# A change to a kernel

A Trainium2 kernel in raw Bass. Each change is traced through the code before it is run; then its result is given, and at the end why.

## The inputs

From the reference program:

~~~python
kernel_name = 'mk_flamingo_gated_d1_seqx_r4_4a05f3'
~~~

The reference program's inputs, by name, type and shape:

~~~text
x: float32 [16, 100, 256]
ctx_1024: float32 [16, 361, 256]
g_xattn: float32 [1]
g_ffn: float32 [1]
L0_xattn_Wq: float32 [256, 256]
L0_xattn_bq: float32 [256]
L0_xattn_Wk: float32 [256, 256]
L0_xattn_bk: float32 [256]
L0_xattn_Wv: float32 [256, 256]
L0_xattn_bv: float32 [256]
L0_xattn_Wh: float32 [256, 256]
L0_xattn_bh: float32 [256]
L0_ffn_norm_w: float32 [256]
L0_ffn_w1: float32 [1024, 256]
L0_ffn_w3: float32 [1024, 256]
L0_ffn_w2: float32 [256, 1024]
L0_ffn_gate_w: float32 [8, 256]
L0_ffn_a1: float32 [8, 16, 256]
L0_ffn_b1: float32 [8, 1024, 16]
L0_ffn_a3: float32 [8, 16, 256]
L0_ffn_b3: float32 [8, 1024, 16]
L0_ffn_a2: float32 [8, 16, 1024]
L0_ffn_b2: float32 [8, 256, 16]
~~~

## The kernel

This version passes the check below. Parts that the changes do not touch are left out, as marked.

~~~python
from contextlib import ExitStack
import concourse.bass as bass
from concourse import mybir
ALU = mybir.AluOpType
ACT = mybir.ActivationFunctionType
F32 = mybir.dt.float32
F32R = mybir.dt.float32r
U32 = mybir.dt.uint32
I32 = mybir.dt.int32
AX = mybir.AxisListType
B, S, D = 16, 100, 256
T, TP = 361, 362
H, DH = 16, 16
KT = D // 128
NQ = 4
T0 = [0, 121, 241]
TW = [121, 120, 120]
NT = len(T0)
UN = NQ * NT
VW = DH + 1
CS = 4 * S
NC = B // 4
# ... lines 23 to 28 stand in the diff
def program(nc, x, ctxT, g_x, g_f, wqT, bq, wkT, bk, wvT, bv, whT, bh,
            norm_w, w1T, w3T, w2T, agT, b1T, b3T, a2T, b2T, out):
    es = ExitStack()
    with es:
        sb = lambda n, s, d=F32: es.enter_context(nc.sbuf_tensor(n, s, d))
        sem = lambda n: es.enter_context(nc.semaphore(n))
        o_dram = nc.dram_tensor("o_dram", [B, H * S, DH], F32, kind="Internal").ap()
        v_dram = nc.dram_tensor("v_dram", [H * S, DH], F32, kind="Internal").ap()
        q_dram = nc.dram_tensor("q_dram", [2, 128, NC, 4 * KT * S], F32, kind="Internal").ap()
        xs = sb("xs", [S, B, D])
        ident = sb("ident", [128, 128])
# ... lines 40 to 46 left out
        nw = sb("nw", [128, KT])
        gf = sb("gf", [128, 1])
        tgf = sb("tgf", [128, 1])
# ... lines 50 to 54 left out
        erow_i = sb("erow_i", [128, 1], I32)
        erow_s = sb("erow_s", [128, 1], I32)
        erow = sb("erow", [128, 1])
        warm_s = sb("warm_s", [S, 1])
        warm_e = sb("warm_e", [S, 1])
        lg = sb("lg", [S, 4, E_])
# ... lines 61 to 65 left out
        tx = sb("tx", [S, 4, D])
        with ExitStack() as early:
            sb0 = lambda n, s, d=F32: early.enter_context(nc.sbuf_tensor(n, s, d))
            wq = sb0("wq", [128, KT, D])
            xn = sb0("xn", [S, 8, D])
            xnT = sb0("xnT", [128, KT, B * S])
            qn = sb0("qn", [128, 2, 2, 4, KT, S], F32R)
        shapes = (("w1", [128, KT, F]), ("w3", [128, KT, F]), ("b1s", [ER, F]), ("b3s", [ER, F]), ("a2", [128, FT, ER]),
                  ("ag", [128, KT, E_ + 2 * ER]), ("w2", [128, FT, D]))
# ... lines 75 to 79 left out
        agx = sb("agx", [128, 2, KT, E_ + 2 * ER], F32R)
        w2l = sb("w2l", shapes[6][1], F32R)
        b2s = sb("b2s", [ER, D])
        mid = ExitStack()
        sba = lambda n, s, d=F32: mid.enter_context(nc.sbuf_tensor(n, s, d))
        wst = sba("wst", [128, 2, KT, D])
        wkv = sba("wkv", [128, 2, 2, KT, D], F32R)
# ... lines 87 to 96 left out
        pt = sba("pt", [121, UN, CS])
        wh = sba("wh", [128, KT, D])
        bqs = sba("bqs", [128, KT])
        bks = sba("bks", [128, KT])
        bhs = sba("bhs", [S, D])
        tbh = sba("tbh", [S, D])
# ... lines 103 to 107 left out
        xr = sba("xr", [S, D])
# ... lines 109 to 111 left out
        w2h = sb("w2h", [128, FT, D], F32R)
# ... lines 113 to 115 left out
        uTh = sb("uTh", [ER, 2, CS], F32R)
        uTl = sb("uTl", [ER, 2, CS], F32R)
        wbT[0] = sb("wbT0", [128, 2, CS])
        sil = sb("sil", [128, 2, CS])
        uth[0] = sb("uth0", [ER, 4, CS], F32R)
        utl[0] = sb("utl0", [ER, 4, CS], F32R)
        mk[0] = sb("mk0", [ER, 2, CS])
        md = sb("md", [ER, CS])
# ... lines 124 to 128 left out
        awsl = sb("awsl", [128, 2, CS], F32R)
        tth[1] = sb("tth1", [128, KT, CS], F32R)
        ttl[1] = sb("ttl1", [128, KT, CS], F32R)
        with ExitStack() as half:
            zt = half.enter_context(nc.sbuf_tensor("zt", [ER, 2, CS], F32))
        fo = sb("fo", [128, 2, CS])
# ... lines 135 to 140 stand in the diff
        pS, pT, pO, pP = ps[0:2], ps[2:5], ps[5], ps[6:8]
        pY, pU, pZ = ps[0:2], ps[2:4], ps[4:6]
        later = NC - 1
        bG = [ps[6]] + [ps[6]] * later
        bU = [(ps[1], ps[0])] + [(ps[7], ps[6])] * later
        bI = [(ps[6], ps[1])] + [(ps[6], ps[7])] * later
        bW = [ps[0]] + [ps[6]] * later
        pX = [(ps[6], ps[6])] + [ps[6:8]] * later
        row_bank = lambda b, half: ps[0] if (b, half) == (B - 1, 1) else pP[(1, 0)[half]]
        LAST = NC * FT - 1
        TERMS = ((0, 0), (1, 0), (0, 1))
        up_w, up_b = ((w1h, w1l), (w3h, w3l)), ((b1h, b1l), (b3h, b3l))
        lo_half, hi_half = slice(0, F // 2), slice(F // 2, F)
        lo_f, hi_f = slice(0, FT // 2), slice(FT // 2, FT)
        pieces = [(ag[:], agx[:, 0], agx[:, 1])]
        for cs, fs in ((lo_half, lo_f), (hi_half, hi_f)):
            pieces += [(w1[:, :, cs], w1h[:, :, cs], w1l[:, :, cs]), (w3[:, :, cs], w3h[:, :, cs], w3l[:, :, cs]),
                       (b1s[:, cs], b1h[:, cs], b1l[:, cs]), (b3s[:, cs], b3h[:, cs], b3l[:, cs]),
                       (a2[:, fs], a2h[:, fs], a2l[:, fs]), (w2[:, fs], w2h[:, fs], w2l[:, fs])]
# ... lines 160 to 168 stand in the diff
        klst = [[sem(f"s_klst{i}_{g}") for g in range(4)] for i in range(3)]
        q_first = sem("s_q_first")
        x_half = sem("s_x_half")
        ones_in = sem("s_ones_in")
        qs0 = sem("s_qs0")
        qst = [sem(f"s_qst{i}") for i in range(3)]
        x_in = [sem(f"s_x_in{i}") for i in range(NC)]
# ... lines 176 to 181 left out
        def wait(eng, name, value):
            s = m[name] if isinstance(name, str) else name
            if isinstance(value, int) and value <= 0:
                return
            eng.wait_ge(s, value)
# ... lines 187 to 194 left out
        def _(sp):
# ... lines 196 to 212 left out
            def body(i):
                if i == -2:
                    for hl in range(2):
                        sp.wait_ge(m[("q_h", "q_l")[hl]], KT)
                        sp.dma_start(q_dram[hl, :, 0, 0:KT * S], qn[:, 0, hl, 0].rearrange("p j s -> p (j s)").bitcast(F32)).then_inc(q_first, 16)
# ... lines 218 to 229 left out
                    for hl in range(2):
                        sp.dma_start(q_dram[hl, :, 0, KT * S:], qn[:, 0, hl, 1:].rearrange("p b j s -> p (b j s)").bitcast(F32)).then_inc(q_out[0], 16)
                if i == -1:
                    sp.wait_ge(m["q_l"], 3 * KT)
                    for hl in range(2):
                        sp.dma_start(q_dram[hl, :, 1, :], qn[:, 1, hl].rearrange("p b j s -> p (b j s)").bitcast(F32)).then_inc(q_out[1], 16)
# ... lines 236 to 242 left out
                if has_k(i) and i >= 0:
                    wait(sp, "pe_st", i * UN)
# ... lines 245 to 262 left out
            for i in STEPS:
                body(i)
                if i == B - 2:
                    for dst, src in second_halves:
                        sp.dma_start(dst, src).then_inc(m["fw2_in"], 16)
            for b in range(0, B, 2):
                sp.wait_ge(m["f_out"], b // 2 + 1)
                sp.dma_start(out[b:b + 2].rearrange("b s d -> s b d"), xs[:, b:b + 2, :]).then_inc(m["done"], 16)
            sp.wait_ge(m["done"], 16 * (B // 2))
        @block.gpsimd
        def _(pool):
            nc.gpsimd.memset(ident[:], 0.0).then_inc(m["ident_ok"], 1)
# ... lines 275 to 281 stand in the diff
                pool.wait_ge(m["wkv_h"], w + 1)
                nc.gpsimd.tensor_tensor(wkv[:, w, 1], wst[:, w], wkv[:, w, 0].bitcast(F32), ALU.subtract).then_inc(m["wkv_l"], 1)
            def ctx_low(b):
                if b == 1:
                    pool.wait_ge(m["ctx_ha"], 1)
                else:
                    pool.wait_ge(m["ctx_h"], b if b else 1)
                nc.gpsimd.tensor_tensor(cth[:, b % 2, 1], craw[:, b % 2], cth[:, b % 2, 0].bitcast(F32), ALU.subtract).then_inc(m["ctx_l"], 1)
            def q_load(b, row, hl):
                src = q_dram[hl].rearrange("(g o p) c s -> o p g c s", g=4, o=2)[:, :, :, b // 4, b % 4 * KT * S:(b % 4 + 1) * KT * S]
# ... lines 292 to 302 left out
            late = ((w1[:, :, lo_half], w1T[:, :, lo_half]), (w3[:, :, lo_half], w3T[:, :, lo_half]), (w2[:, lo_f], w2T[:, lo_f]),
                    (b1s[:, lo_half], b1T[:, lo_half]), (b3s[:, lo_half], b3T[:, lo_half]), (a2[:, lo_f], a2T[:, lo_f]), (ag[:], agT), (b2s[:], b2T))
            def late_load(n):
# ... lines 306 to 309 left out
                pool.dma_start(dst, src).then_inc(m["fw_in"], 16)
# ... lines 311 to 322 left out
            def body(i):
# ... lines 324 to 327 left out
                if i >= -1 and has_k(i):
                    wait(pool, "pe_st", i * UN)
# ... lines 330 to 333 left out
                if 2 <= i < B:
                    pool.wait_ge(m["xn_ok"], B - 2)
                    pool.wait_ge(m["tbh_ok"], 1)
                    for b in range(i - 2, B if i == B - 1 else i - 1):
                        nc.gpsimd.tensor_tensor(xs[:, b, :], xs[:, b, :], tbh[:], ALU.add).then_inc(m["xb_ok"], 1)
                if i >= 0 and has_k(i):
                    wait(pool, "pe_st", i * UN)
# ... lines 341 to 346 left out
                if i == -1:
                    pool.dma_start(bhs[:], spread(bh.rearrange("(o d) -> o d", o=1), 0, S)).then_inc(m["sm_in"], 16)
                    pool.dma_start(gx[:], spread(g_x.rearrange("(o d) -> o d", o=1), 0, 128)).then_inc(m["sm_in"], 16)
                    pool.dma_start(gf[:], spread(g_f.rearrange("(o d) -> o d", o=1), 0, 128)).then_inc(m["sm_in"], 16)
                    pool.dma_start(nw[:], norm_w).then_inc(m["sm_in"], 16)
            def w_low(p):
                whole_w, high, low = pieces[p]
                pool.wait_ge(m["a_w"], p + 1)
                nc.gpsimd.tensor_tensor(low, whole_w, high.bitcast(F32), ALU.subtract).then_inc(m["p_w"], 1)
            def second(n):
                pool.wait_ge(m["d_mk"], 2 * n + 2)
                nc.gpsimd.tensor_tensor(md[:], mk[n % 2][:, 1], mk[n % 2][:, 0], ALU.subtract).then_inc(m["p_md"], 1)
# ... lines 359 to 366 left out
            def slot_low(g, slot):
                pool.wait_ge(m["a_awh"], 2 * g + slot + 1)
                nc.gpsimd.tensor_tensor(awl[:, g % 2, slot], hb[:, slot], awh[:, g % 2, slot].bitcast(F32), ALU.subtract).then_inc(m["p_awl"], 1)
            def sum_low(g):
                pool.wait_ge(m["a_sh"], g + 1)
                nc.gpsimd.tensor_tensor(awsl[:, g % 2], aws[:], awsh[:, g % 2].bitcast(F32), ALU.subtract).then_inc(m["p_sl"], 1)
# ... lines 373 to 386 left out
            for g in range(NC * FT):
                c, f = g // FT, g % FT
                if c + 1 < NC and f == 6:
# ... lines 390 to 394 left out
                if c + 1 < NC:
# ... lines 396 to 400 left out
        def _(act):
# ... lines 402 to 407 left out
            def high_w(w):
                wait(act, ("wk_in", "wv_in")[w], (32, 16)[w])
                nc.scalar.activation(wkv[:, w, 0], wst[:, w], ACT.Copy).then_inc(m["wkv_h"], 1)
            def ctx_high():
                act.wait_ge(ctx_in[1], 16)
                act.wait_ge(m["craw_ok"], 1)
                nc.scalar.activation(cth[:, 1, 0], craw[:, 1], ACT.Copy).then_inc(m["ctx_ha"], 1)
            def ctx_high_of(b):
                act.wait_ge(ctx_sw[b % 2], 16 * (b // 2))
                act.wait_ge(m["pe_v"], NT * (b - 1))
                nc.scalar.activation(cth[:, b % 2, 0], craw[:, b % 2], ACT.Copy).then_inc(m["ctx_h"], 1)
            def turned(n):
                act.wait_ge(m["xnT_t"], n + 1)
                nc.scalar.activation(xnT[:, :, 2 * n * S:2 * (n + 1) * S].rearrange("p k (b s) -> p b k s", b=2),
                                     (pT[2], pO)[n % 2][:, 0:2 * KT * S].rearrange("p (b k s) -> p b k s", b=2, k=KT),
                                     ACT.Copy).then_inc(m["xnT_ok"], 1)
# ... lines 424 to 429 left out
            def q_store(c):
                act.wait_ge(m["q_l"], c * KT + 2 * KT)
                for hl in range(2):
                    act.dma_start(q_dram[hl, :, c, :], qn[:, c % 2, hl].rearrange("p b j s -> p (b j s)").bitcast(F32)).then_inc(q_out[c % 2], 16)
# ... lines 434 to 440 left out
            def v_out(b, t):
                bank = (pS[0], pS[1], pT[2])[t] if b == 0 else pP[1] if b == 1 and t == 1 else pP[0]
                act.wait_ge(m["pe_v"], NT * b + t + 1)
                nc.scalar.activation(va[0:TW[t], b % 3, t, :, 0:DH],
                                     bank[0:TW[t], 0:D].rearrange("p (h d) -> p h d", h=H),
                                     ACT.Copy).then_inc(m["act_v"], 1)
            def row_out(b, half):
                row_copy(b, half)
                row_send(b, half)
            def row_copy(b, half):
                act.wait_ge(m["pe_cT"], 2 * b + half + 1)
                wait(act, ("cr_a", "cr_b")[half], 16 * b)
                nc.scalar.activation(crow[:, half, :], row_bank(b, half)[0:H // 2, 0:S], ACT.Copy).then_inc(m["act_c"], 1)
            def row_send(b, half):
                act.wait_ge(m["act_c"], 2 * b + half + 1)
                act.dma_start(QS[b % 3][96:97, 2 * half:2 * half + 2, :, :, :].rearrange("o a b c d -> o (a b c d)").bitcast(F32),
                              crow[:, half, :].bitcast(F32)).then_inc(m[("cr_a", "cr_b")[half]], 16)
            def expo(b, u):
                n = b * UN + u
                t = u % NT
                act.wait_ge(m["pe_st"], n + 1)
                wait(act, "pe_pv", n - UN + 1)
# ... lines 463 to 515 left out
            def w_high(p):
                whole_w, high, low = pieces[p]
                if p == 0:
                    act.wait_ge(m["fw_in"], 8 * 16)
                    act.wait_ge(m["pe_v"], NT * B)
                    act.wait_ge(m["pe_st"], (B - 2) * UN)
                if p == 7:
                    act.wait_ge(m["fw2_in"], 6 * 16)
                nc.scalar.activation(high, whole_w, ACT.Copy).then_inc(m["a_w"], 1)
            def normed_x(n, k):
                b = 4 * n + k
                act.wait_ge(m["nw"], 13 if n < 2 else 26)
                wait(act, "pe_t1", 2 * n)
                nc.scalar.activation(tx[:, k], xs[:, b, :], ACT.Identity, bias=nms[:, b:b + 1], scale=scl[:, b:b + 1]).then_inc(m["a_tx"], 1)
            def tokens_high(n, j):
                act.wait_ge(m["pe_t1"], 2 * n + j + 1)
                if n == 0:
                    act.wait_ge(m["pe_st"], (B - 2) * UN)
                bank = pX[n][j]
                nc.scalar.activation(tth[n % 2][:, j], bank[:, 0:CS], ACT.Copy, scale=nw[:, j:j + 1]).then_inc(m["a_tth"], 1)
            def halves_of_weight(n):
                act.wait_ge(m["d_dm"], n + 1)
                wait(act, "pe_w", n)
                nc.scalar.activation(th[:], dm[:], ACT.Tanh, scale=0.5).then_inc(m["a_th"], 1)
            def u_high(n, a):
                act.wait_ge(m["pe_u"], 2 * n + a + 1)
                nc.scalar.activation(uTh[:, a], bU[n][a][:, 0:CS], ACT.Copy).then_inc(m["a_uh"], 1)
# ... lines 543 to 546 left out
                nc.scalar.activation(sil[:, slot], pU[0][:, 0:CS], ACT.Silu).then_inc(m["a_sil"], 1)
            def slot_high(g, slot):
                act.wait_ge(m["d_aw"], 2 * g + slot + 1)
                wait(act, "pe_z", g - 1)
                nc.scalar.activation(awh[:, g % 2, slot], hb[:, slot], ACT.Copy).then_inc(m["a_awh"], 1)
            def sum_high(g):
# ... lines 553 to 558 stand in the diff
            def body(i):
                b = i + 2
                if has_o(i):
                    wait(act, "pe_pv", i * UN)
                    wait(act, "pe_oT", i - 1)
                    nc.scalar.activation(osb[:].rearrange("p q s -> p (q s)"), pO[:, 0:CS], ACT.Copy).then_inc(m["act_o"], 1)
# ... lines 565 to 577 left out
                if has_k(i):
                    wait(act, "pe_pv", i * UN)
# ... lines 580 to 595 left out
                expo(i, 11)
                if has_k(i):
                    v_out(b, 2)
                if has_c(i):
                    ctx_high_of(i + 3)
                if i == 0:
# ... lines 602 to 608 stand in the diff
                    for k in range(4):
                        normed_x(0, k)
                if i == B - 2:
                    w_high(2)
                    w_high(3)
            def last_step(i):
                row_out(i, 1)
                expo(i, 0)
                act.wait_ge(m["pe_pv"], i * UN)
                act.wait_ge(m["pe_oT"], i - 1)
                nc.scalar.activation(osb[:].rearrange("p q s -> p (q s)"), pO[:, 0:CS], ACT.Copy).then_inc(m["act_o"], 1)
# ... lines 620 to 640 left out
                nc.scalar.activation(warm_s[:], nmr[:, 0:1], ACT.Silu).then_inc(m["silu_ok"], 1)
            for i in range(0, B - 1):
                body(i)
            last_step(B - 1)
            act.wait_ge(m["pe_pv"], B * UN)
            act.wait_ge(m["pe_oT"], B - 1)
            nc.scalar.activation(osb[:].rearrange("p q s -> p (q s)"), pO[:, 0:CS], ACT.Copy).then_inc(m["act_o"], 1)
            for g in range(NC * FT):
# ... lines 649 to 654 stand in the diff
                if more and f < 2 and c:
# ... lines 656 to 664 stand in the diff
                if g == 0:
                    slot_high(g, 0)
                slot_high(g, 1)
                if g < LAST:
                    sum_high(g)
                if more and f == 2:
                    tokens_high(c + 1, 0)
                    tokens_high(c + 1, 1)
                if more and f == 4:
                    u_high(c + 1, 0)
                    u_high(c + 1, 1)
            out_half(NC - 1)
        @block.vector
        def _(dve):
# ... lines 679 to 695 left out
            def spread_of(n, b0, b1):
# ... lines 697 to 700 left out
                nc.vector.tensor_scalar(rv[:, b0:b1], mv[:, b0:b1, 1], LN_EPS, None, ALU.add).then_inc(m["st2"], 1)
# ... lines 702 to 707 left out
            def normed(b0, b1):
                for b in range(b0, b1):
                    nc.vector.tensor_scalar(xn[:, b % 8, :], xs[:, b, :], rstd[:, b:b + 1], nmr[:, b:b + 1],
                                            ALU.mult, ALU.add).then_inc(m["xn_ok"], 1)
            def q_low(c, j, r=slice(0, 4)):
                dve.wait_ge(m["q_h"], c * KT + j + 1)
                nc.vector.scalar_tensor_tensor(qn[:, c % 2, 1, r, j, :], pT[j][:, r.start * S:r.stop * S].rearrange("p (b s) -> p b s", b=r.stop - r.start),
                                               bqs[:, j:j + 1], qn[:, c % 2, 0, r, j, :].bitcast(F32),
                                               ALU.add, ALU.subtract).then_inc(m["q_l"], 1)
            def k_low(b, j):
# ... lines 718 to 721 left out
                nc.vector.scalar_tensor_tensor(kn[:, b % 2, 1, j, :], pP[(1, 0)[j]][:, 0:TP], bks[:, j:j + 1],
                                               kn[:, b % 2, 0, j, :].bitcast(F32), ALU.add, ALU.subtract).then_inc(m["dve_kl"], 1)
            def variance(b):
                dve.wait_ge(m["dve_x1"], b + 1)
                nc.vector.bn_stats(stats[:, b, :], xs[:, b, :]).then_inc(m["g0"], 1)
                dve.wait_ge(m["g0"], b + 1)
                nc.vector.bn_aggr(mv[:, b, :], stats[:, b, :]).then_inc(m["g1"], 1)
            def root(group, k):
                r = slice(group * (B // 2), (group + 1) * (B // 2))
                if k:
                    wait(dve, "nw", 13 * group + k)
                else:
                    wait(dve, "g1", (group + 1) * (B // 2))
                if k == 0:
                    last = nc.vector.tensor_scalar(tmpv[:, r], mv[:, r, 1], 1.0 + RMS_EPS, RMS_EPS * LN_EPS, ALU.mult, ALU.add)
                elif k == 1:
                    last = nc.vector.tensor_scalar(gi[:, r], tmpv[:, r].bitcast(I32), 1, None, ALU.logical_shift_right)
                elif k == 2:
                    last = nc.vector.tensor_scalar(scl[:, r].bitcast(I32), gi[:, r], -1.0, float(0x5F3759DF), ALU.mult, ALU.add)
# ... lines 741 to 746 left out
                else:
                    last = nc.vector.scalar_tensor_tensor(scl[:, r], rt[:, r], 1.5, scl[:, r], ALU.add, ALU.mult)
                last.then_inc(m["nw"], 1)
            def tokens_low(n, j):
                dve.wait_ge(m["a_tth"], 2 * n + j + 1)
                bank = pX[n][j]
# ... lines 753 to 760 stand in the diff
                wait(dve, "pe_w", n)
                for k in range(4):
                    nc.vector.max(top[:, k], lg[:, k]).then_inc(m["d_max"], 1)
                for k in range(4):
                    dve.wait_ge(m["d_max"], 4 * n + k + 1)
                    nc.vector.max_index(topi[:, k], top[:, k], lg[:, k]).then_inc(m["d_idx"], 1)
                nc.vector.tensor_tensor(dm[:].rearrange("p (b o) -> p b o", o=1), top[:, :, 0:1], top[:, :, 1:2], ALU.subtract).then_inc(m["d_dm"], 1)
                dve.wait_ge(m["d_idx"], 4 * n + 4)
                nc.vector.tensor_copy(pk[:, 0:2].rearrange("p q b -> p b q"), topi[:, :, 0:2]).then_inc(m["d_ix"], 1)
            def w_low(p):
                whole_w, high, low = pieces[p]
                dve.wait_ge(m["a_w"], p + 1)
                nc.vector.tensor_tensor(low, whole_w, high.bitcast(F32), ALU.subtract).then_inc(m["d_w"], 1)
            def weights_of_two(n):
                dve.wait_ge(m["pe_w"], n + 1)
                for slot, half in ((0, 0.5), (1, -0.5)):
                    nc.vector.tensor_scalar(wbT[n % 2][:, slot], bW[n][:, 0:CS], half, 0.5, ALU.mult, ALU.add).then_inc(m["d_wb"], 1)
            def u_low(n, a):
                dve.wait_ge(m["a_uh"], 2 * n + a + 1)
                nc.vector.tensor_tensor(uTl[:, a], bU[n][a][:, 0:CS], uTh[:, a].bitcast(F32), ALU.subtract).then_inc(m["d_ul"], 1)
            def masks(n):
                dve.wait_ge(m["pe_ix"], n + 1)
                for slot in range(2):
                    nc.vector.tensor_scalar(mk[n % 2][:, slot], bI[n][slot][:, 0:CS], erow[:, 0:1], 2.0,
# ... lines 785 to 803 left out
            def summed(g):
# ... lines 805 to 807 left out
                nc.vector.tensor_tensor(aws[:], hb[:, 0], hb[:, 1], ALU.add).then_inc(m["d_aws"], 1)
            def slot_low_last():
                dve.wait_ge(m["a_awh"], 2 * LAST + 2)
                dve.wait_ge(m["pe_z"], LAST - 1)
                nc.vector.tensor_tensor(awl[:, LAST % 2, 1], hb[:, 1], awh[:, LAST % 2, 1].bitcast(F32), ALU.subtract).then_inc(m["d_al"], 1)
            def low_rank_last(slot):
                dve.wait_ge(m["pe_z"], LAST + slot + 1)
                dve.wait_ge(m["pe_out"], 2 * (NC - 1))
                nc.vector.tensor_tensor(zt[:, slot], pZ[slot][:, 0:CS], mk[(NC - 1) % 2][:, slot], ALU.mult).then_inc(m["d_zt"], 1)
            def low_rank(c):
                dve.wait_ge(m["pe_z"], FT * (c + 1))
                wait(dve, "pe_out", 2 * c)
                for slot in range(2):
                    nc.vector.tensor_tensor(zt[:, slot], pZ[slot][:, 0:CS], mk[c % 2][:, slot], ALU.mult).then_inc(m["d_zt"], 1)
# ... lines 822 to 827 stand in the diff
            def added(c, pair):
                dve.wait_ge(m["pe_out"], 2 * c + pair + 1)
                xb = xs[:, 4 * c + 2 * pair:4 * c + 2 * pair + 2, :].rearrange("p b d -> p (b d)")
                nc.vector.scalar_tensor_tensor(xb, ps[6 + pair][0:S, 0:2 * D], tgf[0:S, :], xb, ALU.mult, ALU.add).then_inc(m["f_out"], 1)
            def shares(i):
                dve.wait_ge(m["pe_oT"], i)
# ... lines 834 to 844 left out
            def first_sum(i):
                dve.wait_ge(m["pe_y"], i)
                wait(dve, "xb_ok", i - 1)
                nc.vector.scalar_tensor_tensor(xs[:, i - 2, :], pP[1][0:S, 0:D], tgx[0:S, :], xs[:, i - 2, :],
                                               ALU.mult, ALU.add).then_inc(m["dve_x1"], 1)
            def head(b, h):
                n = b * H + h
                dve.wait_ge(m["pe_s"], n + 1)
                if h % 8 == 0:
                    wait(dve, "pe_cT", 2 * b - 1 + h // 8)
# ... lines 855 to 865 stand in the diff
            normed(0, 2)
            ctx_high(0)
            stat(1)
            dve.wait_ge(m["wq_in"], 32)
            q_low(0, 0, slice(0, 1))
            spread_of(1, 4, 8)
# ... lines 872 to 908 left out
            def body(i):
# ... lines 910 to 940 left out
                if i == 1:
                    dve.wait_ge(m["pe_y"], 1)
                    dve.wait_ge(m["tg_ok"], 1)
                    nc.vector.tensor_tensor(bhs[:], pP[1][0:S, 0:D], bhs[:], ALU.add).then_inc(m["bh_ok"], 1)
# ... lines 945 to 964 left out
                turned_o(i)
                first_u(0, 0)
                first_u(0, 1)
                first_sum(i)
                weights_of_two(0)
                variance(13)
# ... lines 971 to 981 stand in the diff
                if g == 1:
                    first_sum(B)
                weighted(g, 0)
                if g == 1:
                    variance(14)
                if g == 2:
# ... lines 988 to 1004 left out
                    added(c - 1, 0)
                    added(c - 1, 1)
                if c == 0 and 1 <= f < 4:
                    w_low(5 + 2 * f)
                if g == 4:
                    variance(15)
# ... lines 1011 to 1020 stand in the diff
                    masks(c + 1)
                    first_u(c + 1, 0)
                if more and f == 6:
                    first_u(c + 1, 1)
                    weights_of_two(c + 1)
            low_rank_last(0)
            slot_low_last()
            low_rank_last(1)
            dve.wait_ge(m["d_zt"], 2 * NC)
            dve.wait_ge(m["pe_b2"], 2 * (NC - 1))
            nc.vector.tensor_tensor(zm[:], zt[:, 0], zt[:, 1], ALU.add).then_inc(m["d_zm"], 1)
            out_half(NC - 1)
            added(NC - 1, 0)
            added(NC - 1, 1)
        @block.tensor
        def _(pe):
            mm = nc.tensor.matmul
            pe.wait_ge(m["ident_ok"], 2)
            def turn(n):
# ... lines 1040 to 1046 left out
                for k in range(2):
                    for j in range(KT):
                        last = nc.tensor.transpose((pT[2], pO)[n % 2][:, (k * KT + j) * S:(k * KT + j + 1) * S],
                                                   xn[:, (2 * n + k) % 8, j * 128:(j + 1) * 128], ident[0:S, 0:S])
                last.then_inc(m["xnT_t"], 1)
            def q_proj(c, j):
# ... lines 1053 to 1057 left out
                for k in range(KT):
                    last = mm(pT[j][:, 0:CS], wq[:, k, j * 128:(j + 1) * 128], xnT[:, k, c * CS:(c + 1) * CS],
# ... lines 1060 to 1066 left out
            def k_part(b, j, p0, p1):
                for p in range(p0, p1):
                    (hw, hc), k = TERMS[p // KT], p % KT
                    last = mm(pP[(1, 0)[j]][:, 0:TP], wkv[:, 0, hw, k, j * 128:(j + 1) * 128],
                              cth[:, b % 2, hc, k, :], start=p == 0, stop=p == 5)
# ... lines 1072 to 1075 left out
            def v_part(b, t, p0, p1):
                bank = (pS[0], pS[1], pT[2])[t] if b == 0 else pP[1] if b == 1 and t == 1 else pP[0]
                for p in range(p0, p1):
                    (hw, hc), k = TERMS[p // KT], p % KT
                    last = mm(bank[0:TW[t], 0:D], cth[:, b % 2, hc, k, T0[t]:T0[t] + TW[t]],
                              wkv[:, 1, hw, k, :], start=p == 0, stop=p == 5)
                if p1 == 6:
                    last.then_inc(m["pe_v"], 1)
            def s_head(b, h):
# ... lines 1085 to 1096 left out
                mm(pS[h % 2][0:S, 0:TP], QS[b % 3][0:96, g, h % 2, j, :], KS[b % 3][0:96, g, j, :],
                   start=True, stop=True).then_inc(m["pe_s"], 1)
            def row_turn(b, half):
                wait(pe, "dve_s", H * b + 8 * half + 8)
                rows = (72, H // 2)[half]
                nc.tensor.transpose(row_bank(b, half)[0:rows, 0:S], nmax[:, half, 0:rows],
                                    ident[0:S, 0:S]).then_inc(m["pe_cT"], 1)
# ... lines 1104 to 1107 left out
            def st_unit(b, u):
                n = b * UN + u
# ... lines 1110 to 1112 left out
                if u == UN // 2:
                    wait(pe, "cr_b", 16 * (b + 1))
                wait(pe, "act_e", n - 2)
                for j in range(KT):
                    last = mm(pT[u % 3][0:TW[t], j * 2 * S:(j + 1) * 2 * S],
# ... lines 1118 to 1120 left out
            def pv_unit(b, u):
                n = b * UN + u
# ... lines 1123 to 1127 left out
                for g in range(4):
                    last = mm(pO[32 * g:32 * g + VW, q * S:(q + 1) * S], va[0:TW[t], b % 3, t, 4 * q + g, :],
                              pt[0:TW[t], u, g * S:(g + 1) * S], start=t == 0, stop=t == NT - 1)
                last.then_inc(m["pe_pv"], 1)
            def o_turn(i):
# ... lines 1133 to 1138 left out
                for q in range(NQ):
                    last = nc.tensor.transpose(pP[1][0:S, q * 128:(q + 1) * 128], osb[:, q, :], ident[:])
                last.then_inc(m["pe_oT"], 1)
            def on_turn(i):
# ... lines 1143 to 1149 left out
                for j in range(KT):
                    last = nc.tensor.transpose(pP[1][:, j * S:(j + 1) * S],
                                               xr[:, j * 128:(j + 1) * 128], ident[0:S, 0:S])
                last.then_inc(m["pe_onT"], 1)
            def y_proj(i):
# ... lines 1155 to 1157 left out
                for k in range(KT):
                    last = mm(pP[1][0:S, 0:D], ot[:, k, :], wh[:, k, :], start=k == 0, stop=k == KT - 1)
                last.then_inc(m["pe_y"], 1)
            tt, ut, agw = (tth, ttl), (uth, utl), (agx[:, 0], agx[:, 1])
            def token_turn(n, j):
                bank = pX[n][j]
                if n == 0:
                    if j == 0:
                        pe.wait_ge(m["act_c"], 2 * (B - 1))
                    else:
                        pe.wait_ge(m["d_ttl"], 1)
                elif n == 1:
                    pe.wait_ge(m["dve_x1"], B)
                else:
                    pe.wait_ge(m["f_out"], 2 * (n - 1))
                pe.wait_ge(m["a_tx"], 4 * n + 4)
                for k in range(4):
                    last = nc.tensor.transpose(bank[:, k * S:(k + 1) * S], tx[:, k, j * 128:(j + 1) * 128], ident[0:S, 0:S])
                last.then_inc(m["pe_t1"], 1)
            def gate(n):
                if n == 0:
                    pe.wait_ge(m["p_w"], 1)
                    pe.wait_ge(m["dve_s"], H * B)
                pe.wait_ge(m["d_ttl"], 2 * n + 2)
                for k in range(4):
                    cs, both = slice(k * S, (k + 1) * S), slice(2 * k * E_, 2 * (k + 1) * E_)
                    one = slice(2 * k * E_, (2 * k + 1) * E_)
                    mm(bG[n][0:S, both], tth[n % 2][:, 0, cs], agx[:, :, 0, 0:E_], start=True, stop=False)
                    for j in range(KT):
# ... lines 1187 to 1192 stand in the diff
                        pe.wait_ge(m["d_lg"], n + 1)
                    elif a:
                        pe.wait_ge(m["act_c"], 2 * B)
                    for t, (hw, hc) in enumerate(TERMS):
                        for j in range(KT):
                            last = mm(bU[n][a][:, 0:CS], agw[hw][:, j, E_ + a * ER:E_ + (a + 1) * ER],
                                      tt[hc][n % 2][:, j, :], start=t + j == 0, stop=t + j == 3)
                    last.then_inc(m["pe_u"], 1)
            def index_turn(n):
                pe.wait_ge(m["d_ul"], 2 * n + 2)
                pe.wait_ge(m["d_ix"], n + 1)
                for slot in range(2):
                    for k in range(4):
                        last = nc.tensor.transpose(bI[n][slot][:, k * S:(k + 1) * S], spread(pk[:, slot, k:k + 1], 1, 128), ident[0:S, 0:S])
                last.then_inc(m["pe_ix"], 1)
            def weight_turn(n):
                pe.wait_ge(m["d_mk"], 2 * n + 2)
                pe.wait_ge(m["a_th"], n + 1)
                for k in range(4):
                    last = nc.tensor.transpose(bW[n][:, k * S:(k + 1) * S], spread(th[:, k:k + 1], 1, 128), ident[0:S, 0:S])
                last.then_inc(m["pe_w"], 1)
            def up(g, a):
                c, f = g // FT, g % FT
                fs = slice(f * 128, (f + 1) * 128)
                if g == 0:
                    pe.wait_ge(m["act_e"], B * UN)
                    pe.wait_ge(m["p_w"], 5)
                if g == FT // 2:
                    pe.wait_ge(m["d_w"], 4)
# ... lines 1222 to 1225 left out
                for t, (hw, hc) in enumerate(TERMS):
                    for j in range(KT):
                        mm(pU[a][:, 0:CS], up_w[a][hw][:, j, fs], tt[hc][c % 2][:, j, :], start=t + j == 0, stop=False)
                if f == 0 and a == 0:
                    pe.wait_ge(m["d_u0"], 2 * c + 2)
                for t, (hw, hc) in enumerate(TERMS):
                    last = mm(pU[a][:, 0:CS], up_b[a][hw][:, fs], ut[hc][c % 2][:, a, :], start=False, stop=t == 2)
                last.then_inc(m[("pe_h1", "pe_h3")[a]], 1)
            def delta(g, a):
# ... lines 1235 to 1242 left out
                for t, (hw, hc) in enumerate(TERMS):
                    last = mm(pU[a][:, 0:CS], up_b[a][hw][:, fs], ut[hc][c % 2][:, 2 + a, :], start=False, stop=t == 2, skip_group_check=True)
                last.then_inc(m[("pe_h1", "pe_h3")[a]], 1)
            def low(g):
                c, f = g // FT, g % FT
                if g == 0:
                    pe.wait_ge(m["act_o"], B)
                    pe.wait_ge(m["p_w"], 6)
                elif f == 0:
                    pe.wait_ge(m["d_zt"], 2 * c)
                if g == FT // 2:
                    pe.wait_ge(m["d_w"], 5)
                pe.wait_ge(m["a_awh"], 2 * g + 2)
                for slot in range(2):
                    for hw, w in enumerate((a2h, a2l)):
                        mm(pZ[slot][:, 0:CS], w[:, f, :], awh[:, g % 2, slot], start=f + hw == 0, stop=False)
                pe.wait_ge(m["p_awl"], 2 * g + 2)
                for slot in range(2):
                    last = mm(pZ[slot][:, 0:CS], a2h[:, f, :], awl[:, g % 2, slot], start=False, stop=f == FT - 1)
                last.then_inc(m["pe_z"], 1)
            def down(g, half):
                c, f = g // FT, g % FT
                ds = slice(half * 128, (half + 1) * 128)
                if f == 0 and c:
                    pe.wait_ge(m[("a_fo", "d_fo")[half]], c)
                if half == 0:
                    if g == 0:
                        pe.wait_ge(m["d_wb"], 2)
                        pe.wait_ge(m["p_w"], 7)
                    if g == FT // 2:
                        pe.wait_ge(m["d_w"], 6)
                    pe.wait_ge(m["a_sh"], g + 1)
                    pe.wait_ge(m["p_sl"], g + 1)
                for t, (hw, hc) in enumerate(TERMS):
                    last = mm(pY[half][:, 0:CS], (w2h, w2l)[hw][:, f, ds], (awsh, awsl)[hc][:, g % 2], start=f + t == 0, stop=False)
                if half:
                    last.then_inc(m["pe_fy"], 1)
            def low_last(slot):
                f = FT - 1
                pe.wait_ge(m["a_awh"], 2 * LAST + slot + 1)
                for w in (a2h, a2l):
                    mm(pZ[slot][:, 0:CS], w[:, f, :], awh[:, LAST % 2, slot], start=False, stop=False)
# ... lines 1285 to 1288 left out
                mm(pZ[slot][:, 0:CS], a2h[:, f, :], awl[:, LAST % 2, slot], start=False, stop=True).then_inc(m["pe_z"], 1)
            def down_last(slot):
                for half in range(2):
                    ds = slice(half * 128, (half + 1) * 128)
                    for t, (hw, hc) in enumerate(TERMS):
                        mm(pY[half][:, 0:CS], (w2h, w2l)[hw][:, FT - 1, ds], (awh, awl)[hc][:, LAST % 2, slot], start=False, stop=False)
            def out_turn_last():
                pe.wait_ge(m["d_wb"], 2 * NC)
                pe.wait_ge(m["a_fo"], NC)
                for k in range(4):
                    nc.tensor.transpose(ps[6 + k // 2][0:S, k % 2 * D:k % 2 * D + 128], fo[:, 0, k * S:(k + 1) * S], ident[:])
                pe.wait_ge(m["d_fo"], NC)
                for k in range(4):
                    col = k % 2 * D + 128
# ... lines 1303 to 1308 stand in the diff
                    mm(pY[half][:, 0:CS], b2s[:, half * 128:(half + 1) * 128], zm[:], start=False, stop=True).then_inc(m["pe_b2"], 1)
            def out_turn(c):
                pe.wait_ge(m["a_fo"], c + 1)
                pe.wait_ge(m["d_fo"], c + 1)
                pe.wait_ge(m["d_wb"], 2 * min(c + 2, NC))
                for k in range(4):
                    for half in range(2):
                        col = k % 2 * D + half * 128
                        last = nc.tensor.transpose(ps[6 + k // 2][0:S, col:col + 128], fo[:, half, k * S:(k + 1) * S], ident[:])
                    if k % 2:
                        last.then_inc(m["pe_out"], 1)
            for _ in range(34):
                nc.tensor.transpose(pP[0][:, 0:128], ident[:], ident[:])
# ... lines 1322 to 1372 left out
            pe.wait_ge(m["xnT_ok"], 2 * NC)
            pe.wait_ge(m["q_l"], KT * NC + KT)
            def body(i):
# ... lines 1376 to 1449 left out
                for u in range(UN):
                    pv_unit(i, u)
                second_rows(i + 1)
            def last_step(i):
# ... lines 1454 to 1456 left out
                gate(0)
# ... lines 1458 to 1472 left out
                for u in range(UN):
# ... lines 1474 to 1477 left out
            for g in range(NC * FT):
                c, f = g // FT, g % FT
                n = c + 1
                up(g, 0)
                up(g, 1)
                if g == 0:
                    o_turn(B)
# ... lines 1485 to 1494 stand in the diff
                    down(g - 1, 0)
                delta(g, 1)
                if g:
                    down(g - 1, 1)
                if g < 2:
                    on_turn(B + g)
                if c and f == 1:
                    out_turn(c - 1)
                if n < NC:
                    if f == 2:
# ... lines 1505 to 1511 stand in the diff
                        index_turn(n)
                    if f == 6:
                        weight_turn(n)
            low_last(0)
            down_last(0)
            low_last(1)
            down_last(1)
            down_low(NC - 1)
            out_turn_last()
INPUTS = ("x ctxT g_x g_f wqT bq wkT bk wvT bv whT bh norm_w w1T w3T w2T agT b1T b3T a2T b2T").split()
def kernel(**inputs):
# ... lines 1523 to 1530 left out
    order = np.arange(D).reshape(4, KT, 2 * DH).transpose(1, 0, 2).reshape(-1)
    gate_a = np.concatenate([f("gate_w"), f("a1").reshape(ER, D), f("a3").reshape(ER, D)], axis=0)
    laid = {
# ... lines 1534 to 1540 left out
        "b1T": np.ascontiguousarray(f("b1").transpose(0, 2, 1).reshape(ER, F)),
        "b3T": np.ascontiguousarray(f("b3").transpose(0, 2, 1).reshape(ER, F)),
        "a2T": halves(f("a2").reshape(ER, F)),
        "b2T": np.ascontiguousarray(f("b2").transpose(0, 2, 1).reshape(ER, D)),
# ... lines 1545 to 1550 left out
    args.append(nc.dram_tensor("y", (B, S, D), F32, kind="ExternalOutput").ap())
# ... lines 1552 to 1554 left out
~~~

## The check

Each version is built for the chip and then run in the instruction-level simulator with its race detector on. The run must end, and the outputs must be finite and agree with the reference within bounds. A version can fail by a data race, a semaphore race, a deadlock, NaN or inf, wrong values, a read of memory that it has not written, or a refusal by the build. The simulator fills memory that was never written with NaN and refuses most reads of bytes that still belong to an earlier tile. The race detector takes semaphore waits and drains, with what follows from them, as order. Queue order serves between TensorE's matmuls and transposes, except in the row-tile case below; on another engine it does not order a compute instruction's write after an earlier compute instruction's read, whatever the distance. It also counts as data races, when nothing orders them, two engines on one PSUM bank and 32-partition quadrant, reads included; two matmuls from different row tiles of one tiling mode into one bank and quadrant; and two Pool instructions in which different Q7 cores both read or both write the same 16 partitions, the cores being counted from each operand's start partition. A wait on an engine's compute instruction covers its earlier compute instructions. Most reads of SBUF or PSUM bytes last written under another tensor's name are refused, padding included.

## Change 1, to the kernel above

~~~diff
--- before.py
+++ after.py
@@ -23,6 +23,7 @@
 E_, R, F = 8, 16, 1024
 FT = F // 128
 ER = E_ * R
+GR = 72
 LN_EPS, RMS_EPS = 1e-5, 1e-6
 def spread(ap, axis, n):
     return ap.broadcast_to([n if i == axis else w for i, w in enumerate(ap.shape)])
@@ -135,6 +136,12 @@
         zm = sb("zm", [ER, CS])
         mk[1] = sb("mk1", [ER, 2, CS])
         wbT[1] = sb("wbT1", [128, 2, CS])
+        g72 = sb("g72", [128, KT, GR], F32R)
+        gl = sb("gl", [GR, CS])
+        b2h = sb("b2h", [ER, D], F32R)
+        b2l = sb("b2l", [ER, D], F32R)
+        zmh = sb("zmh", [ER, CS], F32R)
+        zml = sb("zml", [ER, CS], F32R)
         uth[1] = sb("uth1", [ER, 4, CS], F32R)
         utl[1] = sb("utl1", [ER, 4, CS], F32R)
         ps = [es.enter_context(nc.psum_tensor(f"bank{i}", [128, 512], F32)) for i in range(8)]
@@ -160,9 +167,9 @@
         names = ("wq_in wk_in wv_in w_in sm_in cr_a cr_b exp_ok xo xi zero craw_ok ident_ok st0 st1 st2 st3 rstd_ok nmr_ok xb_ok xn_ok xn1_ok xnT_t xnT_ok ones va_ok "
                  "q_mm q_h q_l tg_ok bh_ok tbh_ok wkv_h wkv_l ctx_ha ctx_h ctx_l pe_k act_kh dve_kl pe_v act_v "
                  "pe_cT act_c pe_s dve_s pe_st act_e pe_pv act_o pe_oT dve_rz dve_on pe_onT dve_ot pe_y dve_x1 done "
-                 "fw_in fw2_in iota_ok erow_s erow_ok tgf_ok g0 g1 nw a_w p_w a_tx pe_t1 a_tth d_ttl pe_g d_lg d_max d_idx d_dm d_ix d_w silu_ok a_th "
+                 "fw_in fw2_in erow_s g0 g1 nw a_w p_w a_tx pe_t1 a_tth d_ttl pe_g d_lg d_max d_idx d_dm d_ix d_w silu_ok a_th "
                  "nm_ok pe_u a_uh d_ul pe_ix d_mk p_md pe_w d_wb d_u0 p_u1 pe_h1 pe_h3 a_sil d_hb d_aw a_awh p_awl d_aws a_sh p_sl d_al "
-                 "pe_z d_zt d_zm pe_fy pe_b2 a_fo d_fo pe_out f_out").split()
+                 "pe_z d_zt d_zm x_d x_a a_gl a_zm d_zl pe_fy pe_b2 a_fo d_fo pe_out f_out").split()
         m = {n: sem("s_" + n) for n in names}
         QD = 6 * 16
         kst = [[sem(f"s_kst{i}_{g}") for g in range(4)] for i in range(3)]
@@ -275,7 +282,7 @@
             pool.wait_ge(m["ident_ok"], 1)
             nc.gpsimd.affine_select(out=ident[:], in_=ident[:], compare_op=ALU.not_equal, fill=1.0, base=0,
                                     pattern=[[-1, 128]], channel_multiplier=1).then_inc(m["ident_ok"], 1)
-            nc.gpsimd.iota(erow_i[:], pattern=[[0, 1]], base=0, channel_multiplier=1).then_inc(m["iota_ok"], 1)
+            nc.gpsimd.iota(erow_i[:], pattern=[[0, 1]], base=0, channel_multiplier=1).then_inc(m["ident_ok"], 1)
             for n in range(3):
                 nc.gpsimd.memset(QS[n][:].bitcast(F32), 0.0).then_inc(m["zero"], 1)
             def low_w(w):
@@ -553,6 +560,21 @@
                 act.wait_ge(m["d_aws"], g + 1)
                 wait(act, "pe_fy", g - 1)
                 nc.scalar.activation(awsh[:, g % 2], aws[:], ACT.Copy).then_inc(m["a_sh"], 1)
+            def gate_table():
+                act.wait_ge(m["a_w"], 1)
+                act.wait_ge(m["p_w"], 1)
+                act.wait_ge(m["x_d"], 1)
+                for hl in range(2):
+                    nc.scalar.activation(g72[:, :, hl * E_:(hl + 1) * E_], agx[:, hl, :, 0:E_].bitcast(F32), ACT.Copy).then_inc(m["x_a"], 1)
+            def logits_copied(n):
+                act.wait_ge(m["pe_g"], 2 * n)
+                nc.scalar.activation(gl[:], bG[n][0:GR, 0:CS], ACT.Copy).then_inc(m["a_gl"], 1)
+            def bias_high():
+                nc.scalar.activation(b2h[:], b2s[:], ACT.Copy).then_inc(m["x_a"], 1)
+            def rank_high(c):
+                act.wait_ge(m["d_zm"], c + 1)
+                wait(act, "pe_b2", 2 * c)
+                nc.scalar.activation(zmh[:], zm[:], ACT.Copy).then_inc(m["a_zm"], 1)
             def out_half(c):
                 act.wait_ge(m["pe_b2"], 2 * c + 1)
                 nc.scalar.activation(fo[:, 0], pY[0][:, 0:CS], ACT.Copy).then_inc(m["a_fo"], 1)
@@ -602,7 +624,7 @@
                     q_store(2)
                     act.wait_ge(m["sm_in"], 4 * 16)
                     nc.scalar.activation(tgx[:], gx[:], ACT.Tanh).then_inc(m["tg_ok"], 1)
-                    nc.scalar.activation(tgf[:], gf[:], ACT.Tanh).then_inc(m["tgf_ok"], 1)
+                    nc.scalar.activation(tgf[:], gf[:], ACT.Tanh).then_inc(m["tg_ok"], 1)
                 if i == 1:
                     q_store(3)
                 if i == B - 3:
@@ -649,6 +671,8 @@
                 c, f = g // FT, g % FT
                 more = c + 1 < NC
                 silu(g, 0)
+                if g == 2:
+                    gate_table()
                 if c == 0 and 1 <= f < 4:
                     w_high(5 + 2 * f)
                     w_high(6 + 2 * f)
@@ -656,9 +680,14 @@
                     normed_x(c + 1, 2 * f)
                     normed_x(c + 1, 2 * f + 1)
                 if more and f == 4:
+                    logits_copied(c + 1)
+                if more and f == 5:
                     halves_of_weight(c + 1)
                 if c and f == 1:
+                    rank_high(c - 1)
                     out_half(c - 1)
+                if g == 4:
+                    bias_high()
                 if g:
                     slot_high(g, 0)
                 silu(g, 1)
@@ -753,8 +782,10 @@
                 nc.vector.scalar_tensor_tensor(ttl[n % 2][:, j], bank[:, 0:CS], nw[:, j:j + 1], tth[n % 2][:, j].bitcast(F32),
                                                ALU.mult, ALU.subtract).then_inc(m["d_ttl"], 1)
             def logits(n):
-                dve.wait_ge(m["pe_g"], n + 1)
-                nc.vector.tensor_reduce(lg[:], bG[n][0:S, 0:8 * E_].rearrange("p (b h e) -> p b e h", b=4, h=2), AX.X, ALU.add).then_inc(m["d_lg"], 1)
+                dve.wait_ge(m["pe_g"], 2 * n + 1)
+                width = GR if n else 2 * E_
+                nc.vector.tensor_reduce(lg[:], bG[n][0:S, 0:4 * width].rearrange("p (b w) -> p b w", b=4)[:, :, 0:2 * E_].rearrange("p b (h e) -> p b e h", h=2),
+                                        AX.X, ALU.add).then_inc(m["d_lg"], 1)
             def best_two(n):
                 dve.wait_ge(m["d_lg"], n + 1)
                 wait(dve, "a_th", n)
@@ -822,6 +853,13 @@
                 dve.wait_ge(m["d_zt"], 2 * c + 2)
                 wait(dve, "pe_b2", 2 * c)
                 nc.vector.tensor_tensor(zm[:], zt[:, 0], zt[:, 1], ALU.add).then_inc(m["d_zm"], 1)
+            def bias_low():
+                dve.wait_ge(m["x_a"], 3)
+                nc.vector.tensor_tensor(b2l[:], b2s[:], b2h[:].bitcast(F32), ALU.subtract).then_inc(m["x_d"], 1)
+            def rank_low(c):
+                dve.wait_ge(m["a_zm"], c + 1)
+                wait(dve, "pe_b2", 2 * c)
+                nc.vector.tensor_tensor(zml[:], zm[:], zmh[:].bitcast(F32), ALU.subtract).then_inc(m["d_zl"], 1)
             def out_half(c):
                 dve.wait_ge(m["pe_b2"], 2 * c + 2)
                 nc.vector.tensor_copy(fo[:, 1], pY[1][:, 0:CS]).then_inc(m["d_fo"], 1)
@@ -855,11 +893,11 @@
                 pos = h // 4 * 4 + h % 2 * 2 + h % 4 // 2
                 nc.vector.tensor_reduce(nmax[:, h // 8, pos % 8:pos % 8 + 1], pS[h % 2][0:S, 0:T], AX.X, ALU.max, negate=True).then_inc(m["dve_s"], 1)
             dve.wait_ge(m["nm_ok"], 1)
-            dve.wait_ge(m["iota_ok"], 1)
+            dve.wait_ge(m["ident_ok"], 3)
             nc.vector.tensor_scalar(erow_s[:], erow_i[:], 4, None, ALU.logical_shift_right).then_inc(m["erow_s"], 1)
             dve.wait_ge(m["erow_s"], 1)
-            nc.vector.tensor_copy(erow[:], erow_s[:]).then_inc(m["erow_ok"], 1)
-            dve.wait_ge(m["erow_ok"], 1)
+            nc.vector.tensor_copy(erow[:], erow_s[:]).then_inc(m["erow_s"], 1)
+            dve.wait_ge(m["erow_s"], 2)
             stat(0)
             spread_of(0, 0, 4)
             shift_of(0, 0, 4)
@@ -971,11 +1009,18 @@
             for i in range(0, B - 1):
                 body(i)
             last_step(B - 1)
-            dve.wait_ge(m["tgf_ok"], 1)
+            dve.wait_ge(m["tg_ok"], 2)
             for g in range(NC * FT):
                 c, f = g // FT, g % FT
                 more = c + 1 < NC
                 gated(g, 0)
+                if g == 1:
+                    dve.wait_ge(m["pe_pv"], B * UN)
+                    nc.vector.memset(g72[:].bitcast(F32), 0.0).then_inc(m["x_d"], 1)
+                if g == 4:
+                    bias_low()
+                if c and f == 1:
+                    rank_low(c - 1)
                 if g == 0:
                     shares(B)
                     quotient(B)
@@ -1011,10 +1056,9 @@
                 if more and f == 2:
                     tokens_low(c + 1, 0)
                     tokens_low(c + 1, 1)
-                if more and f == 3:
+                if more and f == 4:
                     logits(c + 1)
                     best_two(c + 1)
-                if more and f == 4:
                     u_low(c + 1, 0)
                     u_low(c + 1, 1)
                 if more and f == 5:
@@ -1187,6 +1231,18 @@
                         mm(bG[n][0:S, one], ttl[n % 2][:, j, cs], agx[:, 0, j, 0:E_], start=False, stop=False)
                     last = mm(bG[n][0:S, both], tth[n % 2][:, 1, cs], agx[:, :, 1, 0:E_], start=False, stop=True)
                 last.then_inc(m["pe_g"], 1)
+            def gate_rows(n):
+                pe.wait_ge(m["d_ttl"], 2 * n + 2)
+                pe.wait_ge(m["x_a"], 2)
+                for hc in range(2):
+                    for j in range(KT):
+                        last = mm(bG[n][0:GR, 0:CS], g72[:, j, :], tt[hc][n % 2][:, j, :], start=hc + j == 0, stop=hc + j == 2)
+                last.then_inc(m["pe_g"], 1)
+            def gate_turn(n):
+                pe.wait_ge(m["a_gl"], n)
+                for k in range(4):
+                    last = nc.tensor.transpose(bG[n][0:S, k * GR:(k + 1) * GR], gl[:, k * S:(k + 1) * S], ident[0:GR, 0:GR])
+                last.then_inc(m["pe_g"], 1)
             def u_proj(n):
                 for a in range(2):
                     if a and n:
@@ -1303,6 +1359,13 @@
                     last = nc.tensor.transpose(ps[6 + k // 2][0:S, col:col + 128], fo[:, 1, k * S:(k + 1) * S], ident[:])
                     if k % 2:
                         last.then_inc(m["pe_out"], 1)
+            def down_low_split(c):
+                pe.wait_ge(m["x_d"], 2)
+                pe.wait_ge(m["d_zl"], c + 1)
+                for half in range(2):
+                    for t, (hw, hc) in enumerate(TERMS):
+                        last = mm(pY[half][:, 0:CS], (b2h, b2l)[hw][:, half * 128:(half + 1) * 128], (zmh, zml)[hc][:], start=False, stop=t == 2)
+                    last.then_inc(m["pe_b2"], 1)
             def down_low(c):
                 pe.wait_ge(m["d_zm"], c + 1)
                 for half in range(2):
@@ -1485,10 +1548,12 @@
                 if g == 1:
                     y_proj(B)
                 if c and f == 1:
-                    down_low(c - 1)
+                    down_low_split(c - 1)
                 if g:
                     low(g - 1)
                 delta(g, 0)
+                if n < NC and f == 4:
+                    gate_turn(n)
                 if g == 2:
                     y_proj(B + 1)
                 if g:
@@ -1505,7 +1570,7 @@
                         token_turn(n, 0)
                         token_turn(n, 1)
                     if f == 3:
-                        gate(n)
+                        gate_rows(n)
                     if f == 4:
                         u_proj(n)
                     if f == 5:
~~~

### Trace

1. Hunks in order.
 - `GR = 72` is added.
 - New SBUF tensors are `g72`, `gl`, `b2h`, `b2l`, `zmh`, `zml`, allocated before `uth1`/`utl1`, which move up.
 - Semaphores: `iota_ok`, `erow_ok`, `tgf_ok` go; `x_d`, `x_a`, `a_gl`, `a_zm`, `d_zl` come.
 - The iota now increments `ident_ok`, the second erow step `erow_s`, and the second Tanh `tg_ok`.
 - ACT gains `gate_table` (g 2), `logits_copied` (f 4), `bias_high` (g 4) and `rank_high` (f 1); `halves_of_weight` moves to f 5.
 - DVE gains the `g72` memset (g 1), `bias_low` (g 4) and `rank_low` (f 1); `logits`/`best_two` move from f 3 to f 4 and read a 72-wide layout for n > 0.
 - PE gains `gate_rows` (f 3), `gate_turn` (f 4) and `down_low_split` (f 1), replacing `gate(n)` and `down_low(c - 1)` in the loop.

2. Merged semaphores. Can PE's `pe.wait_ge(m["ident_ok"], 2)` be met by memset plus iota, before the affine_select? Both are Pool instructions. The Trainium skill's GPSIMD page has each core start instruction N+1 after its own share of N, with completion needing all eight cores, so the iota cannot complete first. DVE waits 3, which needs all three. `erow_s` is incremented only by DVE, 1 then 2, with waits 1 and 2. `tg_ok` is incremented by two ACT instructions in FIFO order, with waits 1 and 2. `x_d` is DVE only and `x_a` ACT only. One engine per counter closes this.

3. Counts of `pe_g`. `gate(0)` gives 1. For n = 1, `gate_rows` gives 2 and `gate_turn` 3; n = 2 gives 4 and 5; n = 3 gives 6 and 7. `logits_copied(n)` waits 2n, which is 2, 4, 6. `logits(n)` waits 2n+1, which is 1, 3, 5, 7. `a_gl` reaches n and `gate_turn` waits n. All match.

4. Arithmetic of the gate. `g72` holds the high half in columns 0:8, the low half in 8:16 and zeros in 16:72. The flags run (hc,j) = (0,0) start, (0,1), (1,0), (1,1) stop; `hc + j == 2` is true only on the last. The output is 72 partitions by 400 columns, 1600 of 2048 bytes. The turn writes 4 x 72 = 288 columns on 100 partitions. `logits` reads `[:, :, 0:2 * E_]` of each 72 and adds over h. The old form had high·high, low·high and high·low; the new one adds only low·low, which is tiny. For n = 0 the width is 16, as before. Values agree.

5. Bank ps[6], n = 1. `token_turn` wrote ps[6] and ps[7]; their readers `tokens_high` and `tokens_low` end at `d_ttl` 4, which `gate_rows` awaits. ACT's copy reads ps[6] after `pe_g` 2, and `gate_turn` overwrites it only after `a_gl`. DVE reads after `pe_g` 3. `u_proj` a = 0 goes to ps[7]; a = 1 to ps[6] waits `d_lg`. `index_turn` waits `d_ul`. No two engines meet. The transposes contract 72 rows, too many for a 64-row tile, so the array use matches the 100-row transposes.

6. First writes of `g72`. The memset covers all of [128, 2, 72], increments `x_d`, and `gate_table` waits `x_d` 1, `a_w` 1 and `p_w` 1 (both halves of piece 0). PE waits `x_a` 2. `gl` is fully written before the turn. WAR on `gl`: `logits_copied(n)` waits on `gate_rows(n)`, issued after `gate_turn(n - 1)` on PE, so that wait covers the earlier read.

7. Does the new place in SBUF collide with an old reader? Tensors from `mid` such as `pt` may lie underneath. The memset waits `pe_pv` at B * UN, the last read of `pt`. At g = 1 `y_proj(B + 1)` has still to read `wh`, but whether 576 bytes of `g72` touch it depends on lines 87 to 115, partly left out. `gl`, `b2h` and `b2l` are written at g = 4, after up(4) on PE, which follows `y_proj(B + 1)` at g = 2. No overlap can be shown from the printed lines.

8. Bias halves. `b2s` arrives under `fw_in`; ACT waited 8 * 16 in `w_high(0)`, which covers all eight late loads. `b2h` takes `x_a` to 3, `bias_low` waits 3 and takes `x_d` to 2, and `down_low_split` waits 2; this implies `b2h` too.

9. Rank halves, c = 0 at g = 9. `rank_high` waits `d_zm` 1; `rank_low` waits `a_zm` 1; PE waits `d_zl` 1. For c = 1 both writers wait `pe_b2` 2, so `zmh`/`zml` are no longer read. The next `zm` is written after `pe_b2` 2c, which follows `d_zl` and therefore `a_zm`: both readers of `zm` are done. The last chunk keeps `down_low(NC - 1)` with `d_zm`, and `pe_b2` ends at 8, which the last `out_half` expects.

10. Deadlock at f = 1? `rank_low(c - 1)` sits right after `gated(g, 0)` and needs `d_zm`, so `low_rank(c - 1)` must come earlier on DVE. Its `pe_z` wait of FT * c is met by `low(g - 1)` at f = 0, so it can run in the f = 0 trip. The call is in left-out lines and cannot be checked. ACT's `rank_high` follows only `silu(g, 0)`, which needs up(g), already issued before `down_low_split`.

11. Deadlock at g = 4? PE: up, `low(3)`, delta(4, 0), `gate_turn` waiting for ACT. ACT: `silu(4, 0)`, copy after `pe_g` 2 (issued at g = 3), `bias_high`. DVE: `gated(4, 0)`, `bias_low`, then later `logits`. At the trip's end PE's `u_proj` waits `d_lg`, ACT's `u_high` waits `pe_u`, and DVE has issued `logits` before `u_low`. `gate_rows(1)` at g = 3 needs `x_a` 2 from g = 2 and `d_ttl` 4 from g = 2. At f = 5 ACT needs `d_dm`, given at f = 4. No cycle appears.

12. `lg` rewritten by `logits(n)` while `max_index` of n - 1 reads? `pe_g` follows `d_ttl` 2n + 2, DVE instructions issued after those reads, so the order holds.

13. Legality and space. The fp32 memset through a bitcast on an F32R tensor repeats the form used for `QS`; ACT and DVE write F32R halves as for `uTh` and `uTl`. The new PSUM readers are ACT and DVE. Semaphores grow by two: 115 in `names`, plus the listed arrays, seems below the 256 on the core, of which some are reserved. The new tensors add 576 + 1600 + 2048 + 3200 = 7424 bytes per partition; the total cannot be formed because allocations are left out.

14. Weighing. Nothing printed gives a certain fault. Remaining risks are the unseen SBUF total, the unseen place of `low_rank`, and the memory under `g72`. The riskiest new access is the memset at g = 1, closed against `pt` by `dve.wait_ge(m["pe_pv"], B * UN)`. A pass is expected.

Verdict before the run: it passes the check (chance of passing: 75 in 100).

### Result

The version passed the check. It also gave the right result on a Trainium2 chip.

## Why change 1 passed

A near version failed with a data race:

~~~text
RaceCondition: Single-core race (core 0)
WRITE(g72) without proper synchronization with prior op READ(pt) which is PE instruction #2148, but this WRITE is only synchronized with PE instructions through #2122.
Prior Instruction I-7848 :  PE Matmult out=[dt.float32@bank5_set+16584:[[512, 17], [1, 100]]] in=[dt.float32@pt_set+2500:[[4800, 121], [1, 100]], dt.float32@va_set+153:[[2448, 121], [1, 17]]] start_tensor_calc=True stop_tensor_calc=False tile_size=(128, 32) tile_position=(0, 32) 
Current Instruction I-3720 : DVE Memset wait:S[s_tg_ok]>=2 out=[dt.float32@g72_set:[[144, 128], [1, 144]]] mode=Const constant=0  update:S[s_x_d]++1
~~~

From that version to this one:

~~~diff
--- before.py
+++ after.py
@@ -672,5 +672,5 @@
                 more = c + 1 < NC
                 silu(g, 0)
-                if g == 0:
+                if g == 2:
                     gate_table()
                 if c == 0 and 1 <= f < 4:
@@ -1011,9 +1011,11 @@
             last_step(B - 1)
             dve.wait_ge(m["tg_ok"], 2)
-            nc.vector.memset(g72[:].bitcast(F32), 0.0).then_inc(m["x_d"], 1)
             for g in range(NC * FT):
                 c, f = g // FT, g % FT
                 more = c + 1 < NC
                 gated(g, 0)
+                if g == 1:
+                    dve.wait_ge(m["pe_pv"], B * UN)
+                    nc.vector.memset(g72[:].bitcast(F32), 0.0).then_inc(m["x_d"], 1)
                 if g == 4:
                     bias_low()
~~~

The weak place is the first write of `g72`. Its bytes lie where `pt` lay, and PE reads `pt` in `pv_unit` until the last step. The printed race rule decides the case: a write needs a semaphore path after those reads. The message supplies the overlap.

The near version put the memset before the DVE loop. Its instruction waited only `s_tg_ok` >= 2, an ACT count raised at `i == 0`, which does not cover PE's last reads of `pt`. DVE was synchronized with PE through #2122, while the matmul reading `pt` is #2148, so READ(`pt`) and WRITE(`g72`) raced.

Here the memset stands at `g == 1` behind `dve.wait_ge(m["pe_pv"], B * UN)`, the count of the last `pv_unit`. The trip at `g == 0` also calls `shares(B)`, which waits `pe_oT` at B, and PE issues `o_turn(B)` after those matmuls. So the new position is probably ordered even without the explicit wait (not run).

`gate_table` waits `x_d` 1, so it moved to `g == 2`. Left at `g == 0`, ACT would stop there before `silu(0, 1)`, which DVE likely needs before it reaches the memset (not run; those DVE lines are left out). PE's `gate_rows` at `f == 3` waits `x_a` 2, so the later copies are still in time.

The trace in hindsight. The forecast was right. Step 7 decided it: it suspected `pt` under `g72`, and steps 7 and 14 named the `pe_pv` wait that covers it. The message confirms that overlap.

Step 10 is false in "ACT's `rank_high` follows only `silu(g, 0)`": for c of 1 and 2, `normed_x(c + 1, 2 * f)` and `normed_x(c + 1, 2 * f + 1)` stand between them at `f == 1`; their `nw` 26 and `pe_t1` 2n counts do not depend on `rank_high`, so the closing holds.

The place of `low_rank` (step 10), the ground under `g72` apart from `pt` (step 7) and the SBUF total (step 13) rested on left-out lines. The pass settles these as to space, races and deadlock in the simulator; the chip run gave the right result.

To carry over. When a new SBUF tensor may reuse bytes of an earlier one, check that its first write, even a memset, is ordered, by waits or drains and what follows from them, after the last use of those bytes by each engine or DMA that used the old tensor, and, when that write is moved later, that no instruction which waits for it stops its engine ahead of work that the write's engine needs before it reaches the write.
